# A change to a kernel

A Trainium2 kernel in raw Bass. Each change is traced through the code before it is run; then its result is given, and at the end why.

## The inputs

From the reference program:

~~~python
kernel_name = 'mk_seq_preln_d1_jaxref_r4_29c9e0'
_drawn_inputs = setup_inputs
def setup_inputs(seed: int=0):
    np.random.seed(seed)
    _w = jnp.asarray
    def _L0_attn_setup():
        import jax, jax.numpy as jnp
        import numpy as np
        NUM_HEADS = 16
        def _l2_normalize_complex(z):
            n = jnp.sqrt(jnp.sum(jnp.abs(z) ** 2, axis=-1, keepdims=True))
            return z / n
        key = jax.random.key(seed)
        k1, k2, k3, k4 = jax.random.split(key, 4)
        B, S, D = (4, 1024, 512)
        scale = 1.0 / np.sqrt(D)
        return {'x': jax.random.normal(k1, (B, S, D), dtype=jnp.float32), 'W_q': jax.random.normal(k2, (D, D), dtype=jnp.float32) * scale, 'W_kv': jax.random.normal(k3, (D, D), dtype=jnp.float32) * scale, 'W_o': jax.random.normal(k4, (D, D), dtype=jnp.float32) * scale}
    _L0_attn_in = _L0_attn_setup()
    def _L0_ffn_setup():
        import jax, jax.numpy as jnp
        import numpy as np
        B, S, H, I = (1, 64, 512, 1536)
        def _quantized_matmul(x, w, scale):
            wq = w.astype(jnp.float8_e4m3fn).astype(x.dtype)
            y = jnp.einsum('bsi,io->bso', x, wq)
            return y * scale
        key = jax.random.key(seed)
        ks = jax.random.split(key, 7)
        return {'x': jax.random.normal(ks[0], (B, S, H), dtype=jnp.float32), 'gate_w': jax.random.normal(ks[1], (H, I), dtype=jnp.float32) * 0.02, 'up_w': jax.random.normal(ks[2], (H, I), dtype=jnp.float32) * 0.02, 'down_w': jax.random.normal(ks[3], (I, H), dtype=jnp.float32) * 0.02, 'gate_scale': jax.random.uniform(ks[4], (I,), dtype=jnp.float32, minval=0.5, maxval=1.5), 'up_scale': jax.random.uniform(ks[5], (I,), dtype=jnp.float32, minval=0.5, maxval=1.5), 'down_scale': jax.random.uniform(ks[6], (H,), dtype=jnp.float32, minval=0.5, maxval=1.5)}
    _L0_ffn_in = _L0_ffn_setup()
    _d = {'L0_attn_x': _L0_attn_in['x'], 'L0_attn_W_q': _L0_attn_in['W_q'], 'L0_attn_W_kv': _L0_attn_in['W_kv'], 'L0_attn_W_o': _L0_attn_in['W_o'], 'L0_ffn_gate_w': _L0_ffn_in['gate_w'], 'L0_ffn_up_w': _L0_ffn_in['up_w'], 'L0_ffn_down_w': _L0_ffn_in['down_w'], 'L0_ffn_gate_scale': _L0_ffn_in['gate_scale'], 'L0_ffn_up_scale': _L0_ffn_in['up_scale'], 'L0_ffn_down_scale': _L0_ffn_in['down_scale']}
    _x0 = _d['L0_attn_x']
    _d['L0_attn_x'] = jax.random.normal(jax.random.fold_in(jax.random.key(seed), 1), (4, 512, 512), dtype=_x0.dtype)
    del _x0
    return _d
def setup_inputs(seed=0):
    import zlib
    import numpy as np
    out = dict(_drawn_inputs(seed))
    spreads = {}
    factors = {}
    for name, (base, spread) in spreads.items():
        noise = np.random.default_rng([zlib.crc32(name.encode()), seed]).standard_normal(out[name].shape)
        drawn = base * np.exp(spread * noise) if base else spread * noise
        out[name] = jnp.asarray(drawn.astype(out[name].dtype))
    for name, factor in factors.items():
        out[name] = (out[name] * factor).astype(out[name].dtype)
    return out
~~~

## The kernel

This version passes the check below. Parts that the changes do not touch are left out, as marked.

~~~python
import numpy as np
import concourse.bass as bass
from concourse import mybir
from contextlib import ExitStack
F32 = mybir.dt.float32
F32R = mybir.dt.float32r
F16 = mybir.dt.float16
BF16 = mybir.dt.bfloat16
U16 = mybir.dt.uint16
ALU = mybir.AluOpType
ACT = mybir.ActivationFunctionType
AX = mybir.AxisListType
P = 128
NB = 4
NT = 4
KT = 4
D = 512
NI = 12
NH = 16
HD = 32
EPS = 1e-5
def constants():
# ... lines 23 to 30 left out
    fwd = np.zeros((P, 2, 64))
    inv = np.zeros((P, 2, 2, P))
    for h in range(4):
        r = slice(HD * h, HD * h + HD)
        fwd[r, 0, 16 * h:16 * h + 16] = fre
        fwd[r, 1, 16 * h:16 * h + 16] = fim
# ... lines 37 to 43 left out
    return (np.concatenate([fwd.reshape(P, -1), ident], 1).astype(np.float32),
            np.concatenate([inv.reshape(P, -1), tri, ones], 1).astype(np.float32))
class Line:
    def __init__(self, sem):
        self.sem, self.n, self.q = sem, 0, []
    def do(self, fn, *after, mark=True):
        self.q.append((fn, after, mark))
        if mark:
            self.n += 1
        return (self.sem, self.n)
    def run(self, eng):
        for fn, after, mark in self.q:
            for sem, value in after:
                eng.wait_ge(sem, value)
            ins = fn(eng)
            if mark:
                ins.then_inc(self.sem, 1)
def build(nc, x, xT, w_q, w_kv, woT, gate_w, up_w, down_w, gs_d, us_d, ds_d, cst_d, cst2_d, out):
    ctx = ExitStack()
    with ctx:
        def sb(name, shape, dt):
            return ctx.enter_context(nc.sbuf_tensor(name, shape, dt))
        def sem(name):
            return ctx.enter_context(nc.semaphore(name))
        cst = sb("cst", [P, 256], F32)
        gu = sb("gu", [P, 3, 8, 512], F16)
        dw = sb("dw", [P, NI, 512], F32R)
        wf = sb("wf", [P, 2, 2, KT, 512], F32R)
        wo = sb("wo", [P, 2, KT, 512], F32R)
        xTr = sb("xTr", [P, 2, 512], F32)
        xTs = sb("xTs", [P, 2, KT, 512], F32R)
        qk = sb("qk", [P, NT, 2, 512], F32)
        ks = sb("ks", [P, 2, NT, 512], F16)
        tu = sb("tu", [P, 2, 512], F32)
        pT = sb("pT", [P, 2, 512], F32R)
        h = sb("h", [P, 2, NT, 512], F32)
        hT = sb("hT", [P, 2, 2, KT, 512], F16)
        fu = sb("fu", [P, 2, 2, 512], F32R)
        sl = sb("sl", [P, 2, 512], F32)
        ff = sb("ff", [P, 2, 512], F32)
        ds = sb("ds", [P, 512], F32)
# ... lines 85 to 91 stand in the diff
        S = sb("S", [P, NT, 32], F32)
        E, Q, y0, ya, yy = (sb(n, [P, NT, 33], F32) for n in ("E", "Q", "y0", "ya", "yy"))
        rv = sb("rv", [P, NT], F32)
        sc = sb("sc", [P, NT, 32], F32)
        E2 = sb("E2", [P, 5, NT], F32)
        wst = sb("wst", [P, 8, 6], F32)
        wmv = sb("wmv", [P, 8, 2], F32)
        fwd = cst[:, 0:128].rearrange("p (a c) -> p a c", a=2)
        ident = cst[:, 128:256]
        cst2 = sl[:, :, :].rearrange("p a n -> p (a n)")[:, 0:768]
        inv = cst2[:, 0:512].rearrange("p (a c) -> p a c", a=4)
        stage = hT[:, 1, :, :, :].rearrange("p a k n -> p (a k n)").bitcast(F32).rearrange("p (s n) -> p s n", s=4)
        raw = [hT[:, 0, :, :, :].rearrange("p a k n -> p (a k n)").bitcast(F32).rearrange("p (s n) -> p s n", s=4),
               gu[:, 1, :, :].rearrange("p k n -> p (k n)").bitcast(F32).rearrange("p (s n) -> p s n", s=4)]
        woR = gu[:, 2, :, :].rearrange("p k n -> p (k n)").bitcast(F32).rearrange("p (s n) -> p s n", s=4)
        def bank(name):
            return ctx.enter_context(nc.psum_tensor(name, [P, 512], F32))
        bd = [bank(f"bd{i}") for i in range(NT)]
        bg, bu = bank("bg"), bank("bu")
        ba = [bank("ba0"), bank("ba1")] + [bg, bu] + bd
        pe, act, dve, pool = (Line(sem(n)) for n in ("s_pe", "s_act", "s_dve", "s_pool"))
        sp = Line(sem("s_sp"))
        sent = {}
        def dma(dst, src, name, *after):
            if name not in sent:
                sent[name] = [sem("d_" + name), 0]
            s = sent[name]
            s[1] += 16
            sp.do(lambda e: e.dma_start(dst, src).then_inc(s[0], 16), *after, mark=False)
            return (s[0], s[1])
        a_free = [[] for _ in ba]
        a_next, a_banks = [0], [8]
        def a_bank():
            i = a_next[0] % a_banks[0]
            a_next[0] += 1
            return i
        xtr_free = [[], []]
        xts_read = []
        t_xts = {}
        t_xtr = {}
        def load_xT(b, k):
            slot = k % 2
            src = xT[P * k:P * k + P, D * b:D * b + D]
            if b == 0:
# ... lines 136 to 145 stand in the diff
                xtr_free[k % 2] = [hi, lo]
            t_xts[b, k] = lo
        t_x = {}
        h_free = [[], []]
        t_mv1 = {}
        mv1_read = []
        def load_x(b):
            for t in range(NT):
                after = h_free[b % 2][t] if h_free[b % 2] else ()
                t_x[b, t] = dma(h[:, b % 2, t, :], x[D * b + P * t:D * b + P * t + P, :], f"x{b % 2}{t}", *after)
        def stats1(b, t):
            st = dve.do(lambda e: e.bn_stats(bst[:, t, :], h[:, b % 2, t, :]), t_x[b, t])
            t_mv1[b, t] = dve.do(lambda e: e.bn_aggr(mv1[:, t, :], bst[:, t, :]), st)
# ... lines 159 to 196 stand in the diff
            b = dve.do(lambda e: e.tensor_tensor(a_ap, a_ap, e_ap, ALU.mult), a)
# ... lines 198 to 211 stand in the diff
                t_sc[b, t] = m
        t_qn = {}
        t_ks = {}
        ks_free = {}
        def head_scale(t, w):
# ... lines 217 to 234 stand in the diff
                    first, last = s == 0 and part == 0, s == t and part == 1
                    c = pe.do(lambda e, s=s, part=part, first=first, last=last: e.matmul(
                        ba[i][:, :], tr16[:, 0 if s == t else 1, :], ks[:, part, s, :], start=first, stop=last),
                        *(([*a_free[i]] + [t_ks[b, t], t_tr16]) if first else []), mark=last)
# ... lines 239 to 255 stand in the diff
        pT_next, pT_bufs = [0], [3]
        pT_at = {}
        t_pT = {}
        def pt_piece(b, t):
            i = a_bank()
            for j in range(KT):
                tp = pe.do(lambda e, j=j: e.transpose(ba[i][:, P * j:P * j + P], qk[:, t, 0, P * j:P * j + P], ident),
                           *([*a_free[i], t_p[b, t]] if j == 0 else []), mark=j == KT - 1)
            qk_free[t, 0] = [tp]
            n = pT_next[0] % pT_bufs[0]
            pT_next[0] += 1
            pT_at[b, t] = n
            dst = pTs[n]
            hi = act.do(lambda e: e.activation(dst[:, 0, :], ba[i][:, :], ACT.Copy), tp, *pT_free[n])
            lo = dve.do(lambda e: e.tensor_tensor(dst[:, 1, :], ba[i][:, :], dst[:, 0, :].bitcast(F32), ALU.subtract), hi)
            a_free[i] = [lo]
            t_pT[b, t] = lo
        t_h = {}
        t_mv2 = {}
        def o_piece(b, t):
            i = a_bank()
            first = True
            src = pTs[pT_at[b, t]]
            for j in range(KT):
                for part_p, part_w in ((0, 0), (0, 1), (1, 0)):
                    last = j == KT - 1 and part_p == 1
                    o = pe.do(lambda e, j=j, part_p=part_p, part_w=part_w, first=first, last=last: e.matmul(
                        ba[i][:, :], src[:, part_p, P * j:P * j + P], wo[:, part_w, j, :], start=first, stop=last),
                        *(([*a_free[i], t_pT[b, t]] + t_wo) if first else []), mark=last)
                    first = False
            pT_free[pT_at[b, t]] = [o]
            hh = h[:, b % 2, t, :]
            t_h[b, t] = dve.do(lambda e: e.tensor_tensor(hh, ba[i][:, :], hh, ALU.add), o, t_x[b, t])
            a_free[i] = [t_h[b, t]]
# ... lines 290 to 299 stand in the diff
        hT_free = [[], []]
        t_hn = {}
        def hn_piece(b, t):
            hn = qk[:, t, 1, :]
            t_hn[b, t] = dve.do(lambda e: e.tensor_scalar(hn, h[:, b % 2, t, :], mv2[:, t, 0:1], E2[:, 4, t:t + 1],
                                                          ALU.subtract, ALU.mult), t_r2[b, t], t_ks[b, t])
        def ht_piece(b, t):
            i = a_bank()
            for k in range(KT):
                tp = pe.do(lambda e, k=k: e.transpose(ba[i][:, P * k:P * k + P], qk[:, t, 1, P * k:P * k + P], ident),
                           *([*a_free[i], t_hn[b, t]] if k == 0 else []), mark=k == KT - 1)
            qk_free[t, 1] = [tp]
            src = ba[i][:, :].rearrange("p (k n) -> p k n", k=KT)
            hi_ap = hT[:, b % 2, 0, :, P * t:P * t + P]
            lo_ap = hT[:, b % 2, 1, :, P * t:P * t + P]
            hi = act.do(lambda e: e.activation(hi_ap, src, ACT.Copy), tp, *hT_free[b % 2])
            lo = dve.do(lambda e: e.tensor_tensor(lo_ap, src, hi_ap, ALU.subtract), hi)
            a_free[i] = [lo]
            t_hT[b, t] = lo
        t_silu = {}
        t_f = {}
        ff_free = [[], []]
        ff_next = [0]
        pending = []
        g_free, u_free = [], []
        fu_free = [[], []]
        t_fu = {}
        def gu_piece(b, i):
            nonlocal g_free, u_free
            c, col = i // 4, P * (i % 4)
            n = b * NI + i
            for w, bk, free in ((0, bg, g_free), (1, bu, u_free)):
                for k in range(KT):
                    for part in range(2):
                        first, last = k == 0 and part == 0, k == KT - 1 and part == 1
                        m = pe.do(lambda e, w=w, bk=bk, k=k, part=part, first=first, last=last: e.matmul(
                            bk[:, :], gu[:, c, 4 * w + k, col:col + P], hT[:, b % 2, part, k, :], start=first, stop=last),
                            *((free + [t_hT[b, t] for t in range(NT)] + t_gu[c]) if first else []), mark=last)
                if w == 0:
                    tg = m
                else:
# ... lines 341 to 346 left out
            f = ff[:, r, :]
# ... lines 348 to 350 left out
            t_f[n] = dve.do(lambda e: e.scalar_tensor_tensor(out=f, in0=bu[:, :], scalar=us[:, i:i + 1], in1=s,
                                                             op0=ALU.mult, op1=ALU.mult), tu_, si, *ff_free[r])
            u_free = [t_f[n]]
            pending.append((n, r, f))
        def split_f():
            n, r, f = pending.pop()
            hi = act.do(lambda e: e.activation(fu[:, n % 2, 0, :], f, ACT.Copy), t_f[n], *fu_free[n % 2])
            lo = dve.do(lambda e: e.tensor_tensor(fu[:, n % 2, 1, :], f, fu[:, n % 2, 0, :].bitcast(F32), ALU.subtract), hi)
            ff_free[r] = [hi, lo]
            t_fu[n] = lo
        d_free = [[] for _ in range(NT)]
        t_d = {}
        def d_piece(b, i):
            n = b * NI + i
            for t in range(NT):
                for part in range(2):
                    t_d[t] = pe.do(lambda e, t=t, part=part: e.matmul(
                        bd[t][:, :], fu[:, n % 2, part, P * t:P * t + P], dw[:, i, :],
                        start=i == 0 and part == 0, stop=i == NI - 1 and part == 1),
                        *((([t_fu[n]] + t_dw[i]) if t == 0 else []) + (d_free[t] if i == 0 else []) if part == 0 else []),
                        mark=part == 1)
            fu_free[n % 2] = [t_d[NT - 1]]
        def fin_piece(b):
            freed = []
            for t in range(NT):
                r = ff_next[0] % 2
                ff_next[0] += 1
                y = ff[:, r, :]
                hh = h[:, b % 2, t, :]
                m = dve.do(lambda e, t=t, y=y: e.tensor_tensor(y, bd[t][:, :], ds[:, :], ALU.mult), t_d[t], t_sc_load, *ff_free[r])
                d_free[t] = [m]
                on = dve if b == NB - 1 else pool
                a = on.do(lambda e, y=y, hh=hh: e.tensor_tensor(hh, y, hh, ALU.add), m)
                ff_free[r] = [a]
                freed.append([dma(out[D * b + P * t:D * b + P * t + P, :], hh, f"o{b % 2}{t}", a)])
            h_free[b % 2] = freed
        chunks = []
        for c in range(3):
            for w, src in ((0, gate_w), (1, up_w)):
                for k in range(KT):
                    chunks.append((src[P * k:P * k + P, 512 * c:512 * c + 512], gu[:, c, 4 * w + k, :], c, None))
            for i in range(4 * c, 4 * c + 4):
                chunks.append((down_w[P * i:P * i + P, :], dw[:, i, :], c, i))
        t_gu = {c: [] for c in range(3)}
# ... lines 395 to 423 stand in the diff
                else:
                    t_dw[i] = [b]
                if n + 4 < len(chunks):
# ... lines 427 to 443 stand in the diff
        t_woR = dma(woR, woT.rearrange("(f p) n -> p f n", p=P), "woR")
        load_xT(1, 0)
        load_xT(1, 1)
# ... lines 447 to 477 stand in the diff
                part, half = j // 2, j % 2
                i = a_bank()
                for par in range(2):
                    m = pe.do(lambda e, i=i, par=par, part=part, half=half: e.matmul(
                        ba[i][:, :], inv[:, 2 * par + part, :], woR[:, 2 * half + par, :], start=par == 0, stop=par == 1),
                        *(a_free[i] + [t_woR, t_cst2] if par == 0 else []), mark=par == 1)
                hi = act.do(lambda e, i=i, j=j: e.activation(wo[:, 0, j, :], ba[i][:, :], ACT.Copy), m)
                lo = dve.do(lambda e, i=i, j=j: e.tensor_tensor(wo[:, 1, j, :], ba[i][:, :],
                                                                wo[:, 0, j, :].bitcast(F32), ALU.subtract), hi)
# ... lines 487 to 554 stand in the diff
            if 6 <= slot <= 9:
# ... lines 556 to 561 stand in the diff
            if slot == 11:
                ht_piece(b, 3)
        def behind_d(b, slot):
            if slot == 1:
# ... lines 566 to 581 stand in the diff
                    hn_piece(b, t)
            if slot == 10:
                ht_piece(b, 2)
# ... lines 585 to 595 stand in the diff
                    fin_piece(b - 1)
                    if b + 1 < NB:
                        load_x(b + 1)
                if b + 2 < NB:
                    if i == 4:
                        load_xT(b + 2, 0)
                        load_xT(b + 2, 1)
                    if 6 <= i < 10:
# ... lines 604 to 612 stand in the diff
            if name[0] == "o":
                sp.do(lambda e: e.nop(), (s[0], s[1]), mark=False)
        with nc.Block() as block:
            @block.sync
            def _(e):
                sp.run(e)
            @block.tensor
            def _(e):
                pe.run(e)
            @block.scalar
            def _(e):
                act.run(e)
            @block.vector
            def _(e):
                dve.run(e)
            @block.gpsimd
            def _(e):
                pool.run(e)
def kernel(L0_attn_x, L0_attn_W_q, L0_attn_W_kv, L0_attn_W_o, L0_ffn_gate_w, L0_ffn_up_w, L0_ffn_down_w,
           L0_ffn_gate_scale, L0_ffn_up_scale, L0_ffn_down_scale):
    import concourse.bacc as bacc
    from concourse.bass_utils import run_bass_kernel_spmd
    x = np.ascontiguousarray(np.asarray(L0_attn_x).reshape(NB * D, D))
    cst, cst2 = constants()
    arrays = {
        "x": x,
        "xT": np.ascontiguousarray(x.T),
        "w_q": np.ascontiguousarray(L0_attn_W_q),
        "w_kv": np.ascontiguousarray(L0_attn_W_kv),
        "woT": np.ascontiguousarray(np.asarray(L0_attn_W_o).T),
        "gate_w": np.ascontiguousarray(L0_ffn_gate_w),
        "up_w": np.ascontiguousarray(L0_ffn_up_w),
        "down_w": np.ascontiguousarray(L0_ffn_down_w),
        "gs": np.ascontiguousarray(np.asarray(L0_ffn_gate_scale).reshape(NI, P).T),
        "us": np.ascontiguousarray(np.asarray(L0_ffn_up_scale).reshape(NI, P).T),
        "ds": np.ascontiguousarray(L0_ffn_down_scale),
        "cst": cst,
        "cst2": cst2,
    }
    nc = bacc.Bacc("TRN2", target_bir_lowering=False, num_devices=1)
    args = [nc.dram_tensor(n + "_dram", a.shape, mybir.dt.from_np(a.dtype), kind="ExternalInput").ap()
            for n, a in arrays.items()]
    out = nc.dram_tensor("out_dram", (NB * D, D), F32, kind="ExternalOutput").ap()
    build(nc, *args, out)
    r = run_bass_kernel_spmd(nc, [{n + "_dram": a for n, a in arrays.items()}], core_ids=[0])
    return r.results[0]["out_dram"].reshape(NB, D, D)
~~~

## The check

Each version is built for the chip and then run in the instruction-level simulator with its race detector on. The run must end, and the outputs must be finite and agree with the reference within bounds. A version can fail by a data race, a semaphore race, a deadlock, NaN or inf, wrong values, a read of memory that it has not written, or a refusal by the build. The simulator fills memory that was never written with NaN and refuses most reads of bytes that still belong to an earlier tile.

## Change 1, to the kernel above

~~~diff
--- before.py
+++ after.py
@@ -85,7 +85,7 @@
         gs = sb("gs", [P, NI], F32)
         us = sb("us", [P, NI], F32)
         tr16 = sb("tr16", [P, 2, P], F16)
-        mq = sb("mq", [P, 2, 512], BF16)
+        mq = sb("mq", [P, 3, 512], BF16)
         bst = sb("bst", [P, 8, 6], F32)
         mv1 = sb("mv1", [P, NT, 2], F32)
         mv2 = sb("mv2", [P, NT, 2], F32)
@@ -136,10 +136,10 @@
                 t_xtr[b, k] = dma(h[:, 1, k, :], src, f"x1{k}")
             else:
                 t_xtr[b, k] = dma(xTr[:, slot, :], src, f"xtr{slot}", *xtr_free[slot])
-        def split_xT(b, k):
+        def split_xT(b, k, on=pool):
             src = h[:, 1, k, :] if b == 0 else xTr[:, k % 2, :]
             hi = act.do(lambda e: e.activation(xTs[:, 0, k, :], src, ACT.Copy), t_xtr[b, k], *xts_read)
-            lo = pool.do(lambda e: e.tensor_tensor(xTs[:, 1, k, :], src, xTs[:, 0, k, :].bitcast(F32), ALU.subtract), hi)
+            lo = on.do(lambda e: e.tensor_tensor(xTs[:, 1, k, :], src, xTs[:, 0, k, :].bitcast(F32), ALU.subtract), hi)
             if b == 0:
                 h_free[1].append([hi, lo])
             else:
@@ -159,38 +159,45 @@
         qk_free = {}
         t_S = {}
         t_qk = {}
-        sq_free = []
+        sq_free = [[], []]
+        t_sq = {}
+        def round_one(b):
+            if b == 0:
+                rnd(pool)
+                expo()
         def qk_piece(b, t):
-            nonlocal sq_free
-            done = []
-            sqs = []
             for w in range(2):
-                i = a_bank()
-                first = True
-                for k in range(KT):
-                    for part_x, part_w in ((0, 0), (0, 1), (1, 0)):
-                        last = k == KT - 1 and part_x == 1
-                        pe_t = pe.do(lambda e, w=w, k=k, part_x=part_x, part_w=part_w, first=first, last=last, i=i: e.matmul(
-                            ba[i][:, :], xTs[:, part_x, k, P * t:P * t + P], wf[:, w, part_w, k, :],
-                            start=first, stop=last),
-                            *(([*a_free[i]] + [t_xts[b, kk] for kk in range(KT)] + t_wf[w]) if first else []), mark=last)
-                        first = False
-                sq = act.do(lambda e, i=i, w=w: e.activation(tu[:, w, :], ba[i][:, :], ACT.Square), pe_t, *sq_free)
-                cp = act.do(lambda e, i=i, w=w: e.activation(qk[:, t, w, :], ba[i][:, :], ACT.Copy),
-                            *qk_free.get((t, w), []))
-                a_free[i] = [cp]
-                sqs.append(sq)
-                done.append(cp)
+                qk_mm(b, t, w)
+                qk_sum(b, t, w)
+                round_one(b - 1)
+        def qk_mm(b, t, w):
+            i = a_bank()
+            first = True
+            for k in range(KT):
+                for part_x, part_w in ((0, 0), (0, 1), (1, 0)):
+                    after = a_free[i] if first else []
+                    if part_x == part_w:
+                        after = after + [t_xts[b, k], t_wf[w, k]]
+                    last = k == KT - 1 and part_x == 1
+                    pe_t = pe.do(lambda e, w=w, k=k, part_x=part_x, part_w=part_w, first=first, last=last, i=i: e.matmul(
+                        ba[i][:, :], xTs[:, part_x, k, P * t:P * t + P], wf[:, w, part_w, k, :],
+                        start=first, stop=last), *after, mark=last)
+                    first = False
+            t_sq[b, t, w] = act.do(lambda e, i=i, w=w: e.activation(tu[:, w, :], ba[i][:, :], ACT.Square), pe_t, *sq_free[w])
+            cp = act.do(lambda e, i=i, w=w: e.activation(qk[:, t, w, :], ba[i][:, :], ACT.Copy),
+                        *qk_free.get((t, w), []))
+            a_free[i] = [cp]
+            t_qk[b, t, w] = cp
             if t == NT - 1:
                 xts_read[:] = [pe_t]
-            for w in range(2):
-                v = tu[:, w, :].rearrange("p (a c j) -> p c a j", a=2, c=NH)
-                red = dve.do(lambda e, w=w, v=v: e.tensor_reduce(S[:, t, NH * w:NH * w + NH], v, AX.XY, ALU.add), sqs[w])
-            sq_free = [red]
+        def qk_sum(b, t, w):
+            v = tu[:, w, :].rearrange("p (a c j) -> p c a j", a=2, c=NH)
+            red = dve.do(lambda e: e.tensor_reduce(S[:, t, NH * w:NH * w + NH], v, AX.XY, ALU.add), t_sq[b, t, w])
+            sq_free[w] = [red]
             t_S[b, t] = red
-            t_qk[b, t] = done
-        def refined_rsqrt(e_ap, q_ap, y_ap, a_ap, out_ap, ready, q_read):
-            sq = act.do(lambda e: e.activation(q_ap, e_ap, ACT.Sqrt), ready, *q_read)
+        def refined_rsqrt(e_ap, q_ap, y_ap, a_ap, out_ap, ready, meanwhile=lambda: None):
+            sq = act.do(lambda e: e.activation(q_ap, e_ap, ACT.Sqrt), ready)
+            meanwhile()
             r = dve.do(lambda e: e.reciprocal(y_ap, q_ap), sq)
             a = dve.do(lambda e: e.scalar_tensor_tensor(out=a_ap, in0=y_ap, scalar=-0.5, in1=y_ap,
                                                         op0=ALU.mult, op1=ALU.mult), r)
@@ -198,14 +205,14 @@
             return dve.do(lambda e: e.scalar_tensor_tensor(out=out_ap, in0=a_ap, scalar=1.5, in1=y_ap,
                                                            op0=ALU.add, op1=ALU.mult), b)
         t_sc = {}
-        def norm_piece(b, ts):
+        def norm_piece(b, ts, meanwhile=lambda: None):
             g = slice(ts[0], ts[-1] + 1)
             n = len(ts)
             ve = dve.do(lambda e: e.tensor_scalar(E[:, g, 0], mv1[:, g, 1], EPS, None, ALU.add), t_mv1[b, ts[-1]])
             r = dve.do(lambda e: e.reciprocal(rv[:, g], E[:, g, 0]), ve)
             ss = dve.do(lambda e: e.tensor_tensor(E[:, g, 1:33], S[:, g, :], rv[:, g].unsqueeze(2).broadcast_to([P, n, 32]),
                                                   ALU.mult), r, t_S[b, ts[-1]])
-            y = refined_rsqrt(E[:, g, :], Q[:, g, :], y0[:, g, :], ya[:, g, :], yy[:, g, :], ss, [])
+            y = refined_rsqrt(E[:, g, :], Q[:, g, :], y0[:, g, :], ya[:, g, :], yy[:, g, :], ss, meanwhile)
             m = dve.do(lambda e: e.tensor_tensor(sc[:, g, :], yy[:, g, 1:33], yy[:, g, 0:1].broadcast_to([P, n, 32]),
                                                  ALU.mult), y)
             for t in ts:
@@ -217,18 +224,21 @@
             return sc[:, t, NH * w:NH * w + NH].unsqueeze(1).unsqueeze(3).broadcast_to([P, 2, NH, 16])
         def split_heads(ap):
             return ap.rearrange("p (a c j) -> p a c j", a=2, c=NH)
-        def scale_piece(b, t):
+        def scale_kv(b, t):
             kn = dve.do(lambda e: e.tensor_tensor(split_heads(qk[:, t, 1, :]), split_heads(qk[:, t, 1, :]),
-                                                  head_scale(t, 1), ALU.mult), t_sc[b, t], t_qk[b, t][1])
+                                                  head_scale(t, 1), ALU.mult), t_sc[b, t], t_qk[b, t, 1])
             hi = act.do(lambda e: e.activation(ks[:, 0, t, :], qk[:, t, 1, :], ACT.Copy), kn, *ks_free.get(t, []))
-            lo = pool.do(lambda e: e.tensor_tensor(ks[:, 1, t, :], qk[:, t, 1, :], ks[:, 0, t, :], ALU.subtract), hi)
-            t_qn[b, t] = dve.do(lambda e: e.tensor_tensor(split_heads(qk[:, t, 0, :]), split_heads(qk[:, t, 0, :]),
-                                                          head_scale(t, 0), ALU.mult), t_qk[b, t][0])
-            t_ks[b, t] = lo
+            t_ks[b, t] = pool.do(lambda e: e.tensor_tensor(ks[:, 1, t, :], qk[:, t, 1, :], ks[:, 0, t, :], ALU.subtract), hi)
+        def scale_q(b, t, on=dve):
+            t_qn[b, t] = on.do(lambda e: e.tensor_tensor(split_heads(qk[:, t, 0, :]), split_heads(qk[:, t, 0, :]),
+                                                         head_scale(t, 0), ALU.mult), t_sc[b, t], t_qk[b, t, 0])
         t_p = {}
-        tu_free = [[]]
+        tu_free = [[], []]
+        t_c = {}
         def tri_piece(b, t):
-            nonlocal sq_free
+            tri_mm(b, t)
+            product(b, t)
+        def tri_mm(b, t):
             i = a_bank()
             for s in range(t + 1):
                 for part in range(2):
@@ -239,17 +249,24 @@
             if t == NT - 1:
                 for s in range(NT):
                     ks_free[s] = [c]
+            t_c[b, t] = (i, c)
+        def product(b, t):
+            i, c = t_c[b, t]
             qn = qk[:, t, 0, :]
-            T, U = tu[:, 0, :], tu[:, 1, :]
-            tt = dve.do(lambda e: e.tensor_tensor(T, qn, ba[i][:, :], ALU.mult), c, t_qn[b, t], *tu_free[0], *sq_free)
+            own = b > 0 or t == 2
+            buf = tu if own else ff
+            T, U = buf[:, 0, :], buf[:, 1, :]
+            tt = dve.do(lambda e: e.tensor_tensor(T, qn, ba[i][:, :], ALU.mult), c, t_qn[b, t],
+                        *tu_free[own], *(sq_free[0] + sq_free[1] if own else []))
             dve.do(lambda e: e.tensor_tensor(U[:, 0:256], qn[:, 0:256], ba[i][:, 256:512], ALU.mult))
             u = dve.do(lambda e: e.tensor_tensor(U[:, 256:512], qn[:, 256:512], ba[i][:, 0:256], ALU.mult))
             a_free[i] = [u]
             r = pool.do(lambda e: e.tensor_tensor(qn[:, 0:256], T[:, 0:256], T[:, 256:512], ALU.subtract), u)
             m = pool.do(lambda e: e.tensor_tensor(qn[:, 256:512], U[:, 0:256], U[:, 256:512], ALU.add))
             z = pool.do(lambda e: e.tensor_copy(split_heads(qn)[:, :, :, 0], split_heads(T)[:, :, :, 0]), r, m)
-            tu_free[0] = [z]
-            sq_free = [z]
+            tu_free[own] = [z]
+            if own:
+                sq_free[:] = [[z], [z]]
             t_p[b, t] = z
         pTs = [pT[:, :, :], fu[:, 0, :, :], fu[:, 1, :, :]]
         pT_free = [[], [], []]
@@ -290,10 +307,10 @@
             st = dve.do(lambda e: e.bn_stats(bst[:, 4 + t, :], hh), t_h[b, t])
             t_mv2[b, t] = dve.do(lambda e: e.bn_aggr(mv2[:, t, :], bst[:, 4 + t, :]), st)
         t_r2 = {}
-        def ln2_piece(b, ts):
+        def ln2_piece(b, ts, meanwhile=lambda: None):
             g = slice(ts[0], ts[-1] + 1)
             ve = dve.do(lambda e: e.tensor_scalar(E2[:, 0, g], mv2[:, g, 1], EPS, None, ALU.add), t_mv2[b, ts[-1]])
-            r = refined_rsqrt(E2[:, 0, g], E2[:, 1, g], E2[:, 2, g], E2[:, 3, g], E2[:, 4, g], ve, [])
+            r = refined_rsqrt(E2[:, 0, g], E2[:, 1, g], E2[:, 2, g], E2[:, 3, g], E2[:, 4, g], ve, meanwhile)
             for t in ts:
                 t_r2[b, t] = r
         t_hT = {}
@@ -395,29 +412,37 @@
         t_dw = {}
         st_free = [[] for _ in range(4)]
         t_st = {}
-        mq_free = [[], []]
+        mq_free = [[], [], []]
         def load_chunk(n):
             t_st[n] = dma(stage[:, n % 4, :], chunks[n][0], f"st{n % 4}", *st_free[n % 4])
-        quant_next = [0]
-        def quant(*on):
-            ns = range(quant_next[0], quant_next[0] + len(on))
-            quant_next[0] += len(on)
-            e1, e2 = {}, {}
-            for n in ns:
+        MQ = 3
+        e_next, r_next = [0], [0]
+        t_e = {}
+        def expo(count=1):
+            for _ in range(count):
+                n = e_next[0]
+                if n == len(chunks):
+                    return
+                assert n < r_next[0] + MQ
+                e_next[0] += 1
+                m = mq[:, n % MQ, :]
                 top = stage[:, n % 4, :].bitcast(U16).rearrange("p (n t) -> p n t", t=2)[:, :, 1]
-                e1[n] = dve.do(lambda e, n=n, top=top: e.tensor_scalar(mq[:, n % 2, :].bitcast(U16), top, 0x7F80, 0x0040,
-                                                                       ALU.bitwise_and, ALU.bitwise_or),
-                               t_st[n], *mq_free[n % 2])
-            for n in ns:
-                e2[n] = dve.do(lambda e, n=n: e.tensor_scalar(mq[:, n % 2, :], mq[:, n % 2, :], 1.5 * 2.0 ** -6, 2.0 ** 20,
-                                                              ALU.max, ALU.mult), e1[n])
-            for n, eng in zip(ns, on):
+                x = dve.do(lambda e, m=m, top=top: e.tensor_scalar(m.bitcast(U16), top, 0x7F80, 0x0040,
+                                                                   ALU.bitwise_and, ALU.bitwise_or),
+                           t_st[n], *mq_free[n % MQ])
+                t_e[n] = dve.do(lambda e, m=m: e.tensor_scalar(m, m, 1.5 * 2.0 ** -6, 2.0 ** 20, ALU.max, ALU.mult), x)
+        def rnd(*on):
+            for eng in on:
+                n = r_next[0]
+                if n == len(chunks):
+                    return
+                r_next[0] += 1
                 _, dst, c, i = chunks[n]
-                w, m = stage[:, n % 4, :], mq[:, n % 2, :]
+                w, m = stage[:, n % 4, :], mq[:, n % MQ, :]
                 after = wo_raw_read if (i is None and c == 2) else raw_read[1] if (i is None and c == 1) else []
-                a = eng.do(lambda e, w=w, m=m: e.tensor_tensor(w, w, m, ALU.add), e2[n])
+                a = eng.do(lambda e, w=w, m=m: e.tensor_tensor(w, w, m, ALU.add), t_e[n])
                 b = eng.do(lambda e, w=w, m=m, dst=dst: e.tensor_tensor(dst, w, m, ALU.subtract), a, *after)
-                mq_free[n % 2] = [b]
+                mq_free[n % MQ] = [b]
                 st_free[n % 4] = [b]
                 if i is None:
                     t_gu[c].append(b)
@@ -427,17 +452,17 @@
                     load_chunk(n + 4)
                 else:
                     hT_free[1].append(b)
-        t_cst = dma(cst[:, :], cst_d, "cst")
-        t_cst2 = dma(cst2, cst2_d, "cst2")
         t_raw = {}
         for w, src in ((0, w_q), (1, w_kv)):
             for f in range(KT):
                 t_raw[w, f] = dma(raw[w][:, f, :], src[P * f:P * f + P, :], f"raw{w}{f}")
             if w == 0:
-                for k in range(KT):
-                    load_xT(0, k)
+                t_cst = dma(cst[:, :], cst_d, "cst")
+        for k in range(KT):
+            load_xT(0, k)
         load_chunk(0)
         load_chunk(1)
+        t_cst2 = dma(cst2, cst2_d, "cst2")
         load_x(0)
         load_chunk(2)
         load_chunk(3)
@@ -447,31 +472,47 @@
         dma(gs[:, :], gs_d, "sc")
         dma(us[:, :], us_d, "sc")
         t_sc_load = dma(ds[:, :], ds_d.rearrange("(a n) -> a n", a=1).broadcast_to([P, D]), "sc")
-        t_tr16 = act.do(lambda e: e.activation(tr16[:, :, :], cst2[:, 512:768].rearrange("p (a n) -> p a n", a=2), ACT.Copy),
-                        t_cst2)
-        t_wf = [[], []]
+        t_wf = {}
         raw_read = [[], []]
         wo_raw_read = []
-        def center(w):
-            js = [(f, KT * w + f) for f in range(KT)]
-            st = [dve.do(lambda e, f=f, j=j: e.bn_stats(wst[:, j, :], raw[w][:, f, :]), t_raw[w, f]) for f, j in js]
-            ag = [dve.do(lambda e, j=j: e.bn_aggr(wmv[:, j, :], wst[:, j, :]), st[f]) for f, j in js]
-            return [dve.do(lambda e, f=f, j=j: e.tensor_scalar(raw[w][:, f, :], raw[w][:, f, :], wmv[:, j, 0:1], None,
-                                                               ALU.subtract), ag[f]) for f, j in js]
+        def center():
+            js = [(w, f, KT * w + f) for w in range(2) for f in range(KT)]
+            st, ag, out = {}, {}, ([], [])
+            for step in range(len(js) + 2):
+                if step < len(js):
+                    w, f, j = js[step]
+                    st[j] = dve.do(lambda e, w=w, f=f, j=j: e.bn_stats(wst[:, j, :], raw[w][:, f, :]), t_raw[w, f])
+                if 1 <= step <= len(js):
+                    j = step - 1
+                    ag[j] = dve.do(lambda e, j=j: e.bn_aggr(wmv[:, j, :], wst[:, j, :]), st[j])
+                if 2 <= step:
+                    w, f, j = js[step - 2]
+                    if w == 0:
+                        ng = dve.do(lambda e, j=j: e.tensor_scalar(wmv[:, j, 1:2], wmv[:, j, 0:1], -1.0, None, ALU.mult), ag[j])
+                        out[w].append(act.do(lambda e, f=f, j=j: e.activation(raw[0][:, f, :], raw[0][:, f, :], ACT.Identity,
+                                                                              bias=wmv[:, j, 1:2]), ng))
+                    else:
+                        out[w].append(dve.do(lambda e, f=f, j=j: e.tensor_scalar(raw[1][:, f, :], raw[1][:, f, :], wmv[:, j, 0:1],
+                                                                                 None, ALU.subtract), ag[j]))
+            return out
         def transform(w, t_c):
-            for k in range(KT):
-                i = a_bank()
-                view = ba[i][:, :].rearrange("p (a n) -> p a n", a=2)
-                for f in range(KT):
-                    m = pe.do(lambda e, f=f, view=view, k=k: e.matmul(view[:, :, 64 * f:64 * f + 64], raw[w][:, f, P * k:P * k + P],
-                                                                     fwd, start=True, stop=True),
-                              *(a_free[i] + [t_cst] if f == 0 else []), *([t_c[f]] if k == 0 else []), mark=f == KT - 1)
-                hi = act.do(lambda e, i=i, k=k: e.activation(wf[:, w, 0, k, :], ba[i][:, :], ACT.Copy), m)
+            at = [a_bank() for _ in range(KT)]
+            done = {}
+            for f in range(KT):
+                for k, i in enumerate(at):
+                    view = ba[i][:, :].rearrange("p (a n) -> p a n", a=2)
+                    done[k] = pe.do(lambda e, f=f, view=view, k=k: e.matmul(
+                        view[:, :, 64 * f:64 * f + 64], raw[w][:, f, P * k:P * k + P], fwd, start=True, stop=True),
+                        *(a_free[i] + [t_cst] if f == 0 else []), *([t_c[f]] if k == 0 else []), mark=f == KT - 1)
+            raw_read[w] = [done[KT - 1]]
+            return at, done
+        def split_wf(w, at, done):
+            for k, i in enumerate(at):
+                hi = act.do(lambda e, i=i, k=k: e.activation(wf[:, w, 0, k, :], ba[i][:, :], ACT.Copy), done[k])
                 lo = dve.do(lambda e, i=i, k=k: e.tensor_tensor(wf[:, w, 1, k, :], ba[i][:, :],
                                                                 wf[:, w, 0, k, :].bitcast(F32), ALU.subtract), hi)
                 a_free[i] = [lo]
-                t_wf[w] = [lo]
-                raw_read[w] = [m]
+                t_wf[w, k] = lo
         t_wo = []
         def transform_o():
             for j in range(KT):
@@ -487,68 +528,111 @@
                 a_free[i] = [lo]
                 t_wo[:] = [lo]
                 wo_raw_read[:] = [m]
-        for k in range(KT):
-            split_xT(0, k)
-        t_c = [center(0), center(1)]
-        transform(0, t_c[0])
-        quant(pool, pool)
-        transform(1, t_c[1])
+        one = dve.do(lambda e: e.memset(Q[:, 0, 0:1], 1.0))
+        act.do(lambda e: e.activation(Q[:, 0, 1:2], Q[:, 0, 0:1], ACT.Sqrt), one)
+        t_c0, t_c1 = center()
+        wf0 = transform(0, t_c0)
+        split_xT(0, 0)
+        split_xT(0, 1)
+        split_xT(0, 2, dve)
+        split_xT(0, 3, dve)
+        split_wf(0, *wf0)
+        wf1 = transform(1, t_c1)
+        expo(2)
+        split_wf(1, *wf1)
         hT_free[0] = raw_read[0]
-        quant(pool, pool)
+        rnd(pool)
+        expo()
+        rnd(pool)
+        qk_mm(0, 0, 0)
+        qk_mm(0, 0, 1)
+        qk_sum(0, 0, 0)
+        qk_sum(0, 0, 1)
+        t_tr16 = act.do(lambda e: e.activation(tr16[:, :, :], cst2[:, 512:768].rearrange("p (a n) -> p a n", a=2), ACT.Copy),
+                        t_cst2)
+        qk_mm(0, 1, 0)
+        qk_mm(0, 1, 1)
         for t in range(NT):
             stats1(0, t)
-        quant(pool, pool)
-        qk_piece(0, 0)
-        qk_piece(0, 1)
-        norm_piece(0, [0, 1])
-        scale_piece(0, 0)
-        scale_piece(0, 1)
-        qk_piece(0, 2)
-        qk_piece(0, 3)
-        norm_piece(0, [2, 3])
-        tri_piece(0, 0)
-        tri_piece(0, 1)
-        quant(pool, pool)
-        scale_piece(0, 2)
-        scale_piece(0, 3)
-        transform_o()
-        load_x(1)
+        expo(2)
+        rnd(pool, pool)
+        qk_sum(0, 1, 0)
+        qk_sum(0, 1, 1)
+        norm_piece(0, [0, 1], lambda: expo(2))
+        rnd(pool, pool)
+        qk_mm(0, 2, 0)
+        qk_mm(0, 2, 1)
+        scale_kv(0, 0)
+        scale_kv(0, 1)
+        qk_sum(0, 2, 0)
+        qk_sum(0, 2, 1)
+        qk_mm(0, 3, 0)
+        qk_mm(0, 3, 1)
+        scale_q(0, 0)
+        scale_q(0, 1)
+        expo(1)
+        qk_sum(0, 3, 0)
+        qk_sum(0, 3, 1)
         split_xT(1, 0)
         split_xT(1, 1)
-        pt_piece(0, 0)
-        pt_piece(0, 1)
-        tri_piece(0, 2)
-        o_piece(0, 0)
-        tri_piece(0, 3)
-        o_piece(0, 1)
-        quant(pool, pool)
         load_xT(1, 2)
         load_xT(1, 3)
-        ln2_piece(0, [0, 1])
+        tri_mm(0, 0)
+        tri_mm(0, 1)
+        norm_piece(0, [2, 3], lambda: product(0, 0))
+        scale_kv(0, 2)
+        scale_kv(0, 3)
+        product(0, 1)
+        scale_q(0, 2)
+        scale_q(0, 3)
+        load_x(1)
+        transform_o()
+        pt_piece(0, 0)
+        tri_mm(0, 2)
+        product(0, 2)
+        pt_piece(0, 1)
+        tri_mm(0, 3)
+        product(0, 3)
+        o_piece(0, 0)
         pt_piece(0, 2)
+        o_piece(0, 1)
+        pt_piece(0, 3)
+        ln2_piece(0, [0, 1], lambda: expo(1))
+        split_xT(1, 2)
+        split_xT(1, 3)
         hn_piece(0, 0)
         hn_piece(0, 1)
+        rnd(pool, pool)
         o_piece(0, 2)
-        pt_piece(0, 3)
+        o_piece(0, 3)
+        ln2_piece(0, [2, 3], lambda: expo(1))
+        hn_piece(0, 2)
+        hn_piece(0, 3)
         ht_piece(0, 0)
         ht_piece(0, 1)
-        o_piece(0, 3)
-        split_xT(1, 2)
-        split_xT(1, 3)
-        ln2_piece(0, [2, 3])
-        hn_piece(0, 2)
-        hn_piece(0, 3)
+        rnd(pool)
+        qk_mm(1, 0, 0)
         ht_piece(0, 2)
         ht_piece(0, 3)
-        quant(pool, pool)
+        qk_mm(1, 0, 1)
+        expo()
+        rnd(pool)
+        qk_sum(1, 0, 0)
+        expo()
+        rnd(pool)
+        qk_sum(1, 0, 1)
+        expo()
+        rnd(pool)
+        expo()
         a_banks[0] = 2
         pT_bufs[0] = 1
         fu_free[:] = pT_free[1:]
         g_free, u_free = a_free[2], a_free[3]
         for t in range(NT):
             d_free[t] = a_free[4 + t]
+            ff_free[t % 2] = tu_free[0]
         def before_d(b, slot):
-            if slot in (0, 1):
+            if slot in (0, 1) and (b, slot) != (1, 0):
                 qk_piece(b, slot)
             if slot == 2:
                 qk_piece(b, 3)
@@ -556,6 +640,10 @@
                 o_piece(b, slot - 6)
             if 5 <= slot <= 8:
                 pt_piece(b, slot - 5)
+            if slot == 3:
+                scale_kv(b, 0)
+            if 4 <= slot <= 7:
+                tri_piece(b, slot - 4)
             if slot == 10:
                 ht_piece(b, 0)
                 ht_piece(b, 1)
@@ -566,16 +654,18 @@
                 qk_piece(b, 2)
                 for t in range(NT):
                     stats1(b, t)
+                    if t == 1:
+                        round_one(b - 1)
             if slot == 2:
                 norm_piece(b, range(NT))
             if slot == 3:
-                scale_piece(b, 0)
-                scale_piece(b, 1)
+                scale_kv(b, 1)
+                scale_q(b, 0)
+                scale_kv(b, 2)
+                scale_kv(b, 3)
             if slot == 4:
-                scale_piece(b, 2)
-                scale_piece(b, 3)
-            if 4 <= slot <= 7:
-                tri_piece(b, slot - 4)
+                for t in range(1, NT):
+                    scale_q(b, t)
             if slot == 9:
                 ln2_piece(b, range(NT))
                 for t in range(NT):
@@ -585,11 +675,15 @@
         for b in range(NB):
             for i in range(NI):
                 gu_piece(b, i)
+                if i < 4:
+                    round_one(b)
                 if b + 1 < NB:
                     before_d(b + 1, i)
                 if (b, i) != (0, 0):
                     d_piece(*divmod(b * NI + i - 1, NI))
                 split_f()
+                if i not in (2, 3):
+                    round_one(b)
                 if b + 1 < NB:
                     behind_d(b + 1, i)
                 if i == 0 and b > 0:
@@ -604,9 +698,8 @@
                         split_xT(b + 2, i - 6)
                         if i < 8:
                             load_xT(b + 2, i - 4)
-                if b == 0 and i < 8:
-                    quant(pool, dve)
-                    quant(pool if i % 2 else dve)
+                if i > 2:
+                    round_one(b)
         d_piece(NB - 1, NI - 1)
         fin_piece(NB - 1)
         for name, s in sent.items():
~~~

### Trace

1. Hunks in order.
   - `mq` goes from two to three slots.
   - `split_xT` gains `on=pool`.
   - `qk_piece` splits into `qk_mm`/`qk_sum`, with `sq_free` per half of `tu` and `t_wf[w, k]`, `t_qk[b, t, w]` keyed finer.
   - `refined_rsqrt` and `norm_piece` gain `meanwhile`.
   - `scale_piece` becomes `scale_kv`/`scale_q`; `tri_piece` becomes `tri_mm`/`product`, and `product` may use `ff`.
   - `ln2_piece` gains `meanwhile`.
   - `quant` becomes `expo`/`rnd` with `MQ = 3`.
   - Input DMAs are reordered.
   - `center`, `transform` and the new `split_wf` are reshaped; a `Sqrt` on `Q` is added.
   - The prologue and the slots of `before_d`, `behind_d` and the main loop are rearranged.

2. Space. `mq` grows 1024 bytes per partition. The large buffers, `cst` through `ds`, add to 203776. `gs`, `us`, `tr16`, `mq` are 48+48+512+3072; `bst`, `mv1`, `mv2` are 192+32+32; that gives 207712. `S`, the five 528-byte tiles, `rv`, `sc`, `E2`, `wst`, `wmv` add 512+2640+16+512+80+192+64 = 4016. The total is 211728. The Trainium skill gives about 208 KiB usable. The margin is about 1,200 bytes, and rounding every tile up to 32 bytes costs only 144. It fits, narrowly.

3. Can the queues deadlock? Every wait is a token from an earlier `do` or `dma` call, so the order of recording is itself a legal order of execution, unless a name is read before it is made. An unmarked `do` returns the count so far: in `transform`, `done[k]` for f=0..2 is such a token, but f=3 is marked and overwrites it. No cycle can form, so what remains is missing or stale tokens.

4. `expo`/`rnd` by hand, with e and r the next indices.
   - `expo(2)` e=2; `rnd` r=1; `expo` e=3; `rnd` r=2.
   - `expo(2)` takes n=3 and 4, both below 2+3, e=5; two rounds r=4.
   - In `norm_piece`, n=5 and 6 are below 7, e=7; two rounds r=6. `expo(1)` n=7<9.
   - First `ln2_piece`: n=8<9, e=9; two rounds r=8. Second: n=9<11, e=10; `rnd` r=9.
   - Then n=10, r=10, n=11, r=11, n=12, r=12, n=13. The loop starts with r=12, e=14.
   
   `round_one` rounds r and prepares r+2, below r+3. The assertion always holds, `mq_free[n % 3]` always names chunk n-3, and `t_st[n]` exists because round n-4 was recorded.

5. Are weights ready when `gu_piece` reads its build-time lists? Chunks 0 to 11 are done before the loop, so `t_gu[0]` and `t_dw[0..3]` are complete. i=0 gives r=14. i=1 makes one round, two in `qk_piece(1,1)`, one, two in `qk_piece(1,2)`, one at `t == 1`: r=21. i=2 adds one and two: r=24, so class 1 is complete before i=4. i=3 ends at 26, then two per trip: 34 after i=7, with chunks 24..31 done before `gu_piece(0, 8)`. r=36 after i=8, before `d_piece(0, 8)` at i=9 needs chunk 32. The last four append to `hT_free[1]` before `ht_piece(1, 0)` at slot 10. No read comes early.

6. `tu` hazards. `qk_mm(0,0,·)`, both sums, then `qk_mm(0,1,·)`: its `Square` waits `*sq_free[w]`, the matching reduction. Tiles 2 and 3 alternate likewise. `product(0,2)` waits `sq_free[0] + sq_free[1]` and then sets both to `[z]`, which `qk_mm(1,0,0)` waits for. In the loop `tri_piece` runs in slots 4 to 7, after `qk_piece(b, 3)` in slot 2. Ordered.

7. `ff` borrowed by `product(0,0)`, `(0,1)`, `(0,3)`: each waits `tu_free[False]`, slot 0. Could `gu_piece` overwrite it while Pool reads? `ff_free[t % 2] = tu_free[0]` hands over the `z` of `product(0,3)`, and `t_f[n]` waits `*ff_free[r]`. That line closes it.

8. PSUM banks. `tri_mm` defers `a_free[i] = [u]` to `product`. Between `tri_mm(0,0)` (bank 0) and its product only `tri_mm(0,1)` takes a bank, bank 1; before `product(0,1)` no other `a_bank` call occurs. `transform(0)` holds banks 0..3, `split_wf(0)` records their release, and `transform(1)` takes 4..7. The f-outer order repeats `start=True` in one bank; the Trainium skill says that clears bits and not data, and nothing accumulates there. Values survive.

9. `center` on ScalarE: `bias=wmv[:, j, 1:2]` is a per-partition column holding -mean, written by `ng` after `ag[j]`; the skill gives `func(scale * in + bias)`. In-place `raw[0]` follows `bn_stats` through `ng`, and the DMA wait is carried with it. `t_c[f]` is appended in f order and awaited at k=0, so the PE order covers k=1..3.

10. Finer matmul waits. With `part_x == part_w`, only (0,0), each k waits `t_xts[b, k]` and `t_wf[w, k]`, both `lo` tokens that follow `hi`. Pairs (0,1) and (1,0) of that k come later on PE. `xts_read` ends as the w=1 token of tile 3, before `split_xT(1,·)` is recorded.

11. `qk` reuse by the early `qk_mm(1,0,·)`: half 0 waits `qk_free[0,0]` from `pt_piece(0,0)`; half 1 is recorded after `ht_piece(0,0)` set `qk_free[0,1]`. `split_xT(1,2)` and `(1,3)` precede it. `hn_piece` waits `t_ks`, so Pool has finished reading half 1.

12. Loop order. `norm_piece` at slot 2 behind; `scale_kv(b,0)` at slot 3 before; `scale_q(b,0)` at slot 3 behind; `tri_piece(b,0)` at slot 4; `scale_q` 1..3 behind slot 4, before `tri_piece(b,1)` at 5. `pt_piece(b,0)` at 5 finds `t_p` from 4. `o_piece(t)` precedes `pt_piece(t+1)`, which matters with one `pT` buffer. Prologue: `pt_piece(0,3)` returns to buffer 0 and waits `o_piece(0,0)`.

13. Remaining. The memset of `Q[:, 0, 0:1]` precedes the warm-up `Sqrt`, which waits `one`. `cst2` arrives later, but `t_tr16` and `transform_o` both wait `t_cst2`. `load_x(1)` waits `h_free[1]`, filled by four `split_xT(0,·)`, VectorE ones included. `meanwhile` touches no `E`, `Q` or `y0`. Some lines of `gu_piece` that write `sl` are left out.

14. Weighing. No stale token, early read or unordered reuse appears. The riskiest access is `product` writing `ff`, closed by `ff_free[t % 2] = tu_free[0]`; the tight SBUF total is the other exposure. The forecast is that this version passes.

Verdict before the run: it passes the check (chance of passing: 87 in 100).

### Result

The version passed the check.

## Why change 1 passed

A near version failed with a data race:

~~~text
RaceCondition: Single-core race (core 0)
WRITE(tu) without proper synchronization with prior op READ(tu) which is DVE instruction #74, but this WRITE is only synchronized with DVE instructions through #71.
Prior Instruction I-4958 : DVE TensorReduce wait:S[s_act]>=28 out=[dt.float32@S_set+64:[[128, 128], [1, 16]]] in=[dt.float32@tu_set:[[1024, 128], [16, 16], [256, 2], [1, 16]]] op=AluOpType.add axis=AxisListType.XY  update:S[s_dve]++1
Current Instruction I-4132 : ACT Activation wait:S[s_dve]>=56 out=[dt.float32@tu_set:[[1024, 128], [1, 512]]] in=[dt.float32@bd2_set:[[512, 128], [1, 512]], 0, 1, 0] func=ActivationFunctionType.Square  update:S[s_act]++1
~~~

From that version to this one:

~~~diff
--- before.py
+++ after.py
@@ -565,10 +565,10 @@
         scale_kv(0, 0)
         scale_kv(0, 1)
+        qk_sum(0, 2, 0)
+        qk_sum(0, 2, 1)
         qk_mm(0, 3, 0)
         qk_mm(0, 3, 1)
         scale_q(0, 0)
         scale_q(0, 1)
-        qk_sum(0, 2, 0)
-        qk_sum(0, 2, 1)
         expo(1)
         qk_sum(0, 3, 0)
@@ -641,5 +641,7 @@
             if 5 <= slot <= 8:
                 pt_piece(b, slot - 5)
-            if 5 <= slot <= 7:
+            if slot == 3:
+                scale_kv(b, 0)
+            if 4 <= slot <= 7:
                 tri_piece(b, slot - 4)
             if slot == 10:
@@ -655,13 +657,12 @@
                     if t == 1:
                         round_one(b - 1)
+            if slot == 2:
+                norm_piece(b, range(NT))
             if slot == 3:
-                norm_piece(b, range(NT), split_f)
-                scale_kv(b, 0)
+                scale_kv(b, 1)
                 scale_q(b, 0)
-                for t in range(1, NT):
-                    scale_kv(b, t)
+                scale_kv(b, 2)
+                scale_kv(b, 3)
             if slot == 4:
-                tri_piece(b, 0)
-                split_f()
                 for t in range(1, NT):
                     scale_q(b, t)
@@ -681,7 +682,6 @@
                 if (b, i) != (0, 0):
                     d_piece(*divmod(b * NI + i - 1, NI))
-                if i not in (3, 4) or b == NB - 1:
-                    split_f()
-                if i != 3:
+                split_f()
+                if i not in (2, 3):
                     round_one(b)
                 if b + 1 < NB:
~~~

The place easiest to break is the single-buffered `tu`. `qk_mm` writes it with `Square`, and `qk_sum` later reduces it. `Square` waits `*sq_free[w]`, and that list is read when `qk_mm` is recorded. The reduction's token counts only if `qk_sum` was recorded first, by `sq_free[w] = [red]`. This rule comes from the code.

In this version `qk_sum(0, 2, 0)` and `qk_sum(0, 2, 1)` precede `qk_mm(0, 3, 0)`, so tile 3's `Square` waits for tile 2's reductions.

The near version recorded those sums after both tile-3 `qk_mm` calls, so `sq_free` still held tile 1's tokens. Its message fits. The prior `TensorReduce` writes `S_set+64`, which in elements is tile 2, half 0 (2 × 32). The later `Square` reads `bd2`: eight banks go to the two transforms, then tiles 0 to 2 take 0 to 5, so `qk_mm(0, 3, 0)` takes `ba[6]`, which is `bd[2]`. The write to `tu` was ordered only through DVE #71, and the read was #74.

In the loop `qk_piece` records `qk_mm`, then `qk_sum`, for each half, so the order holds there. The borrowed `ff` is handed over by `ff_free[t % 2] = tu_free[0]`.

The trace in hindsight. The forecast was right. Step 6 decided it: "Tiles 2 and 3 alternate likewise" is the order that the near version lacked, though step 14 ranked `ff` as the riskier access. Recounted: the 211728-byte total and the margin of about 1,200 bytes, `expo`/`rnd` reaching r=12 and e=14, rounds 14, 21, 24, 26, 34, 36, and banks 0 and 1 for `tri_mm`. The result settles the doubt about the narrow space total. Step 13 leaves the writes of `sl` to left-out lines; the run raised no race there. The chip was not run.

To carry over. When a builder reads a free-list as each instruction is recorded, and a change splits a producer from its consumer, check that the consumer of a single-buffered tile is recorded before the next producer that must wait for it.
